# A change to a kernel

A Trainium2 kernel in Tile. Each change is traced through the code before it is run; then its result is given, and at the end why.

## The inputs

From the reference program:

~~~python
kernel_name = 'mk_prb_d2_jaxref_r4_7aa8d6'
~~~

The reference program's inputs, by name, type and shape:

~~~text
L0_attn_x: float32 [2, 2048, 256]
L0_attn_w_qkv: float32 [256, 768]
L0_attn_w_out: float32 [256, 256]
L0_ffn_w1: float32 [1024, 256]
L0_ffn_b1: float32 [1024]
L0_ffn_w2: float32 [256, 1024]
L0_ffn_b2: float32 [256]
L1_attn_time_mix_k: float32 [256]
L1_attn_time_mix_v: float32 [256]
L1_attn_time_mix_r: float32 [256]
L1_attn_W_k: float32 [256, 256]
L1_attn_W_v: float32 [256, 256]
L1_attn_W_r: float32 [256, 256]
L1_attn_W_o: float32 [256, 256]
L1_attn_time_decay: float32 [256]
L1_attn_time_first: float32 [256]
L1_ffn_router: float32 [256, 8]
L1_ffn_experts_gate: float32 [8, 256, 128]
L1_ffn_experts_up: float32 [8, 256, 128]
L1_ffn_experts_down: float32 [8, 128, 256]
L1_ffn_shared_gate: float32 [256, 256]
L1_ffn_shared_up: float32 [256, 256]
L1_ffn_shared_down: float32 [256, 256]
~~~

## The kernel

This version passes the check below. Parts that the changes do not touch are left out, as marked.

~~~python
from collections import deque
from contextlib import ExitStack
import numpy as np
import concourse.bass as bass
import concourse.tile as tile
from concourse import bass_isa, mybir
from concourse._compat import with_exitstack
from concourse.masks import make_identity
F32 = mybir.dt.float32
F32R = mybir.dt.float32r
F16 = mybir.dt.float16
I32 = mybir.dt.int32
U32 = mybir.dt.uint32
AF = mybir.ActivationFunctionType
ALU = mybir.AluOpType
AX = mybir.AxisListType
PSUM = bass.MemoryType.PSUM
DRAM = bass.MemoryType.DRAM
B, T, C = 2, 2048, 256
NH, HD = 16, 16
HID = 1024
NE = 8
ED = 128
P = 128
CH = 512
NT = CH // P
NCHUNK = B * T // CH
CT = 256
N2 = CT // P
CPB = T // CH
VW = NH * 17 + 15
EPS = 1e-5
NEG = -3.0e38
BOUND = 31.0
LAG = 2
PACE = 560.0
GROUPS = [(0, 4), (4, 7), (7, 8)]
PEQ = mybir.EngineType.PE
SPQ = mybir.EngineType.SP
INPUTS = [
# ... lines 41 to 46 left out
class Layer:
    def __init__(self, tc, io, out, ctx):
        self.tc, self.nc, self.io, self.out, self.ctx = tc, tc.nc, io, out, ctx
        self.V, self.S, self.G, self.PE = tc.nc.vector, tc.nc.scalar, tc.nc.gpsimd, tc.nc.tensor
        pool = lambda n, b, **k: ctx.enter_context(tc.tile_pool(name=n, bufs=b, **k))
        self.cp = pool("const", 1)
        self.sm = pool("small", 2)
        self.psS = pool("psS", 2, space=PSUM)
        self.psPV = pool("psPV", 1, space=PSUM)
        self.psM = pool("psM", 3, space=PSUM)
        self.dr = pool("dr", 1, space=DRAM)
    def mtile(self, name, dt=F32):
        n = CH if dt == F32 else 2 * CH
        return self.psM.tile([P, n], dt, tag="m", name=name)
    def const(self, name, shape, dt=F32):
        return self.cp.tile(shape, dt, tag=name, name=name)
    def setup(self):
        V, G, c, dr = self.V, self.G, self.const, self.dr
        self.id32 = c("id32", [P, P])
# ... lines 66 to 69 left out
        G.iota(self.iota, pattern=[[1, NE]], base=0, channel_multiplier=0, allow_small_or_imprecise_dtypes=True)
        self.iot = c("iot", [P, 40])
        G.iota(self.iot, pattern=[[1, 40]], base=0, channel_multiplier=0, allow_small_or_imprecise_dtypes=True)
# ... lines 73 to 77 left out
        self.xd = [dr.tile([CH, 2 * C], F16, name=f"xd{k}") for k in range(NCHUNK)]
        self.rd = [dr.tile([CH, C], F32, name=f"rd{k}") for k in range(NCHUNK)]
        self.x1d = [dr.tile([CH, C], F32, name=f"x1d{k}") for k in range(NCHUNK)]
        self.x2d = [dr.tile([CH, C], F32, name=f"x2d{k}") for k in range(NCHUNK)]
        self.cap = [CH * (b - a) for a, b in GROUPS]
        self.ntl = [-(-((2 * n + NE * (P - 1)) // P) // 2) * 2 for n in self.cap]
        self.xsd = [dr.tile([NE * (n + P), 2 * C], F16, name=f"xsd{k}") for k, n in enumerate(self.cap)]
        self.yd = [dr.tile([n * P, C], F32, name=f"yd{k}") for k, n in enumerate(self.ntl)]
    def col(self):
        self.nsc += 1
        return self.sc[:, self.nsc - 1 : self.nsc]
    def amax(self, i, src):
        V = self.V
        t = self.sm.tile([P, 1], F32, tag="am1", name="am1")
        V.tensor_reduce(t, src, AX.XY if len(src.shape) == 3 else AX.X, ALU.max, apply_absolute_value=True)
        V.tensor_tensor(self.am[:, i : i + 1], self.am[:, i : i + 1], t, ALU.max)
    def allmax(self, a, b):
        self.G.partition_all_reduce(self.amr[:, a:b], self.am[:, a:b], P, bass_isa.ReduceOp.absmax)
    def pow2(self, src):
        V = self.V
        e, r = self.col(), self.col()
        V.tensor_scalar(e, src, 1e-30, None, ALU.max)
        V.tensor_single_scalar(e.bitcast(I32), e.bitcast(I32), 0x7F800000, ALU.bitwise_and)
        V.reciprocal(r, e)
        return e, r
    def mulc(self, k, *xs):
        o = self.col()
        if len(xs) == 1:
            self.V.tensor_scalar(o, xs[0], k, None, ALU.mult)
        else:
            self.V.tensor_scalar(o, xs[0], xs[1], k, ALU.mult, ALU.mult)
            for x in xs[2:]:
                self.V.tensor_tensor(o, o, x, ALU.mult)
        return o
    def split(self, hi, lo, src, s, eng=None):
        if eng is self.S:
            self.S.activation(hi, src, AF.Copy, scale=s)
        elif eng is self.G:
            self.G.tensor_scalar(hi, src, s, 1.0, ALU.mult, ALU.mult)
        else:
            self.V.tensor_scalar(hi, src, s, None, ALU.mult)
        self.V.scalar_tensor_tensor(lo, src, s, hi, ALU.mult, ALU.subtract)
    def weights_a(self, st, p0):
        nc, V, S, G, PE, io, c = self.nc, self.V, self.S, self.G, self.PE, self.io, self.const
        w1 = st.tile([P, 8, C], F32, name="w1")
        nc.sync.dma_start(w1, io["L0_ffn_w1"].rearrange("(u p) d -> p u d", p=P))
        w2 = st.tile([P, 2, HID], F32, name="w2")
# ... lines 125 to 127 left out
        self.b2 = p0.tile([P, C], F32, name="b2")
        nc.sync.dma_start(self.b2, io["L0_ffn_b2"].partition_broadcast(P))
        wq = st.tile([P, 2, 3 * C], F32, name="wq")
        nc.sync.dma_start(wq, io["L0_attn_w_qkv"].rearrange("(u p) d -> p u d", p=P))
        id16 = st.tile([P, P], F16, name="id16")
        V.tensor_copy(id16, self.id32)
        s1 = st.tile([P, 8, C], F16, name="s1")
        S.activation(s1, w1, AF.Sign)
        s2 = st.tile([P, 2, HID], F16, name="s2")
        S.activation(s2, w2, AF.Sign)
        self.s1T = p0.tile([P, 2, HID], F16, name="s1T")
        self.s2T = p0.tile([P, 8, C], F16, name="s2T")
        for cc in range(2):
# ... lines 141 to 145 left out
        V.tensor_reduce(self.al1, w1, AX.X, ALU.add, apply_absolute_value=True)
        V.tensor_scalar(self.al1, self.al1, 1.0 / C, None, ALU.mult)
        al2 = c("al2", [P, 2])
        V.tensor_reduce(al2, w2, AX.X, ALU.add, apply_absolute_value=True)
# ... lines 150 to 162 left out
        self.sh = self.mulc(2.0**14, rh)
        V.tensor_scalar(al2, al2, self.mulc(2.0**-14 / HID, eh), None, ALU.mult)
        al2d = self.dr.tile([2, P], F32, name="al2d")
        nc.sync.dma_start(al2d.rearrange("u p -> p u"), al2)
        self.al2b = p0.tile([P, C], F32, name="al2b")
        nc.sync.dma_start(self.al2b, al2d.rearrange("u p -> (u p)").partition_broadcast(P))
        self.e0, self.r0 = self.pow2(self.amr[:, 2:3])
# ... lines 170 to 175 left out
    def weights_b(self, st):
        nc, V, S, G, PE, io, c = self.nc, self.V, self.S, self.G, self.PE, self.io, self.const
        wo = st.tile([P, 2, C], F32, name="wo")
# ... lines 179 to 186 left out
        W = {}
        for n in "kvro":
            W[n] = st.tile([P, 2, C], F32, name=f"W{n}")
# ... lines 190 to 192 left out
        gu = st.tile([P, NE + 2, 2, 2 * ED], F32, name="gu")
# ... lines 194 to 200 left out
        dn = st.tile([P, NE + 2, C], F32, name="dn")
# ... lines 202 to 206 left out
        om = self.sm.tile([P, 6], F32, tag="om", name="om")
# ... lines 208 to 222 left out
        self.ou = self.mulc(2.0**-17, self.e0, e1)
# ... lines 224 to 233 left out
        self.gts = self.mulc(2.0**-12, e3)
        e4, r4 = self.pow2(m(8))
        ws4 = self.mulc(2.0**11, r4)
        self.fu = self.mulc(2.0**-8, e3, e3, e4)
# ... lines 238 to 255 left out
        self.gu = c("guw", [P, NE + 2, 2, 2, 2 * ED], F16)
        self.dn = c("dnw", [P, NE + 2, 2, C], F16)
# ... lines 258 to 261 left out
    def layernorm(self, x, xn, name):
        V, G, wk = self.V, self.G, self.sm
        n = x.shape[1]
        st = wk.tile([P, n, 6], F32, tag="lnst", name=f"st{name}")
        mv = wk.tile([P, n, 2], F32, tag="lnmv", name=f"mv{name}")
        rs = wk.tile([P, n], F32, tag="lnrs", name=f"rs{name}")
# ... lines 268 to 272 left out
        for t in range(n):
            V.tensor_scalar(xn[:, t], x[:, t], mv[:, t, 0:1], rs[:, t : t + 1], ALU.subtract, ALU.mult)
    def halves(self, xhl, xn):
        self.S.copy(xhl[:, :, 0:C], xn)
        self.V.tensor_tensor(xhl[:, :, C:], xn, xhl[:, :, 0:C], ALU.subtract)
    def mm3(self, out, lh, ll, rh, rl, start, stop, **k):
        n = len(lh)
        seq = [(lh[i], rh[i]) for i in range(n)] + [(ll[i], rh[i]) for i in range(n)] + [(lh[i], rl[i]) for i in range(n)]
        for i, (a, b) in enumerate(seq):
            self.PE.matmul(out, a, b, start=start and i == 0, stop=stop and i == len(seq) - 1, **k)
    def prepare(self, c, xp):
        nc, V, G = self.nc, self.V, self.G
        x = xp.tile([P, NT, C], F32, tag="x", name=f"x{c}", bufs=3)
        nc.sync.dma_start(x, self.io["L0_attn_x"].flatten_outer_dims()[c * CH : (c + 1) * CH].rearrange("(t p) d -> p t d", p=P))
        xn = xp.tile([P, NT, C], F32, tag="xn", name=f"xn{c}", bufs=1)
        self.layernorm(x, xn, f"a{c}")
        xhl = xp.tile([P, NT, 2 * C], F16, tag="xhl", name=f"xhl{c}")
        self.halves(xhl, xn)
        xT = xp.tile([P, 4, CH], F16, tag="xT", name=f"xT{c}")
# ... lines 292 to 296 left out
        self.s0[c] = (x, xT, xp.tile([P, 8, 2, CH], F16, tag="h", name=f"h{c}"))
    def ffn_in(self, c, u, xp):
        S, PE = self.S, self.PE
        _, xT, h = self.s0[c]
        if u % 2 == 0:
            self.psh = self.psS.tile([P, 2, CH], F32, tag="s", name=f"psh{c}_{u}")
        ps = self.psh[:, u % 2]
        for k in range(4):
            PE.matmul(ps, self.s1T[:, k % 2, u * P : (u + 1) * P], xT[:, k], start=k == 0, stop=k == 3)
        hf = xp.tile([P, CH], F32, tag="hf", name=f"hf{c}_{u}", bufs=3)
        S.activation(hf, ps, AF.Gelu, bias=self.b1[:, u : u + 1], scale=self.al1[:, u : u + 1])
        self.split(h[:, u, 0], h[:, u, 1], hf, self.sh, self.G)
    def ffn_out(self, c, t, xp):
        V, G, PE = self.V, self.G, self.PE
        x, _, h = self.s0[c]
        ps = self.mtile(f"psr{c}_{t}")[:, 0:C]
        for u in range(8):
            for hl in range(2):
                PE.matmul(ps, h[:, u, hl, t * P : (t + 1) * P], self.s2T[:, u], start=u == 0 and hl == 0, stop=u == 7 and hl == 1)
        r = xp.tile([P, C], F32, tag="r", name=f"r{c}_{t}")
        V.tensor_tensor(r, ps, self.al2b, ALU.mult)
        G.tensor_tensor(r, r, x[:, t], ALU.add)
        self.nc.sync.dma_start(self.rd[c][t * P : (t + 1) * P], r)
    def stageA(self, c):
        nc, V, S, G, PE, wk = self.nc, self.V, self.S, self.G, self.PE, self.wk
        i = c % CPB
        ex = self.exact
        SD = F32 if ex else F16
        npk = 1 if ex else 2
        kTs, vs = [], []
        qT = [wk.tile([P, npk, CH], SD, tag="qT", name=f"qT{c}_{g}", bufs=6) for g in range(4)]
        xTs = {}
        def load(t):
            xTs[t] = wk.tile([P, 4, P], F16, tag="xTa", name=f"xTa{c}_{t}", bufs=2)
            nc.sync.dma_start_transpose(xTs[t], self.xd[c][t * P : (t + 1) * P])
        load(0)
        yield 0
        for t in range(NT):
# ... lines 335 to 338 left out
            kT = self.kv.tile([P, 4 * npk, P], SD, tag="kT", name=f"kT{nm}")
            v = self.kv.tile([P, VW], F32, tag="v", name=f"v{nm}")
# ... lines 341 to 352 left out
            ra = wk.tile([P, CH], F32, tag="ra", name=f"ra{nm}", bufs=1)
            rb = wk.tile([P, CH], F32, tag="rb", name=f"rb{nm}", bufs=1)
# ... lines 355 to 359 left out
            rot = wk.tile([P, CH], F32, tag="rot", name=f"rot{nm}", bufs=2)
# ... lines 361 to 366 left out
            else:
                S.activation(ra, rot, AF.Square)
                n2 = self.sm.tile([P, 2 * NH], F32, tag="n2", name=f"n2{nm}")
                V.tensor_reduce(n2, ra.rearrange("p (h e) -> p h e", e=16), AX.X, ALU.add)
                kr = self.sm.tile([P, NH], F32, tag="kr", name=f"kr{nm}")
# ... lines 372 to 384 left out
                bd = self.sm.tile([P, NH], F32, tag="bd", name=f"bd{nm}")
# ... lines 386 to 393 left out
        self.kTs[c], self.vs[c], self.qTs[c] = kTs, vs, qT
    def exact_rows(self, c, t, rq, rk, qT, kT, kTs):
        V, S, PE, wk = self.V, self.S, self.PE, self.wk
        nm = f"{c}_{t}"
# ... lines 398 to 401 left out
        V.tensor_copy(ks[:, :, 0:16], rk)
        def turn(src, dsts, w):
            ps = self.mtile(f"psx{nm}_{w}")
            for g in range(4):
                PE.transpose(ps[:, g * P : (g + 1) * P], src[:, 4 * g : 4 * g + 4, :].rearrange("p a b -> p (a b)"), self.id32)
            for g, dst in enumerate(dsts):
                V.tensor_copy(dst, ps[:, g * P : (g + 1) * P])
# ... lines 409 to 412 left out
        m = self.sm.tile([P, NH, CPB + 1], F32, tag="xm", name=f"xm{nm}")
        V.memset(m, NEG)
        for h in range(NH):
# ... lines 416 to 425 left out
            ra = wk.tile([P, P], F32, tag="ra", name=f"xd{nm}_{h}", bufs=1)
# ... lines 427 to 429 left out
        V.tensor_scalar(qs[:, :, 16:17], qs[:, :, 16:17], -1.0, None, ALU.mult)
        turn(qs, q, 2)
    def scores(self, c, g, j, a):
        V, S, G, PE, wk = self.V, self.S, self.G, self.PE, self.wk
        i, c0 = c % CPB, c - c % CPB
        qT, kT = self.qTs[c], self.kTs[c0 + j // NT][j % NT]
        q0 = max(0, j - i * NT) * P
        pr = 2 * g + a
        s = self.psS.tile([P, 2, CH], F32, tag="s", name=f"s{c}_{g}_{j}_{a}")
        for b in range(2):
            r, n, m = (slice(64 * a + 32 * b, 64 * a + 32 * b + 32), g, 0) if self.exact else (slice(64 * b, 64 * b + 64), pr, a)
            PE.matmul(s[:, b, q0:], kT[r, n, :], qT[g][r, m, q0:], start=True, stop=True)
        if self.exact and j >= i * NT:
            sd = s[:, :, q0 : q0 + P]
            V.tensor_tensor(sd, sd, self.maskT.unsqueeze(1).to_broadcast([P, 2, P]), ALU.add)
        p = wk.tile([P, 2, CH], F32, tag="p", name=f"p{c}_{g}_{j}_{a}", bufs=3)
        S.activation(p[:, :, q0:], s[:, :, q0:], AF.Exp)
        if j >= i * NT:
            pd = p[:, :, q0 : q0 + P]
            G.affine_select(pd, pd, pattern=[[0, 2], [1, P]], compare_op=ALU.is_ge, fill=0.0, base=0, channel_multiplier=-1)
        return p
    def weigh(self, c, g, j, a, p):
        V, PE, wk = self.V, self.PE, self.wk
        i, c0 = c % CPB, c - c % CPB
        nk = (i + 1) * NT
        v = self.vs[c0 + j // NT][j % NT]
        q0 = max(0, j - i * NT) * P
        if j == 0 and a == 0:
            self.pv = self.psPV.tile([P, CH], F32, tag="pv", name=f"pv{c}_{g}")
            if g == 0:
                self.o = wk.tile([P, NT, C], F32, tag="o", name=f"o{c}", bufs=1)
        pv, o = self.pv, self.o
        for b in range(2):
            h, r = 4 * g + 2 * a + b, 64 * a + 32 * b
            PE.matmul(pv[r : r + 32, q0:], v[:, 17 * h : 17 * h + 32], p[:, b, q0:], start=j == 0, stop=j == nk - 1, skip_group_check=True)
        if j < nk - 1 or a == 0:
            return
        oT = wk.tile([P, CH], F32, tag="oT", name=f"oT{c}_{g}", bufs=1)
        V.tensor_copy(oT, pv)
        ps = self.mtile(f"pso{c}_{g}")
        for t in range(NT):
            PE.transpose(ps[:, t * P : (t + 1) * P], oT[:, t * P : (t + 1) * P], self.id32)
        p4 = ps.rearrange("p (t h e) -> p t h e", t=NT, e=32)
        rc = self.sm.tile([P, NT, 4], F32, tag="rc", name=f"rc{c}_{g}")
        V.tensor_scalar(rc, p4[:, :, :, 16], 1e-30, None, ALU.max)
        V.reciprocal(rc, rc)
        for t in range(NT):
            V.tensor_tensor(
                o[:, t, 64 * g : 64 * g + 64].rearrange("p (h e) -> p h e", e=16), p4[:, t, :, 0:16],
                rc[:, t].unsqueeze(2).to_broadcast([P, 4, 16]), ALU.mult,
            )
    def stageC(self, c, o):
        nc, V, S, PE, wk = self.nc, self.V, self.S, self.PE, self.wk
        for t in range(NT):
            r = wk.tile([P, C], F32, tag="r0", name=f"r0{c}_{t}", bufs=2)
            nc.sync.dma_start(r, self.rd[c][t * P : (t + 1) * P])
            oT = wk.tile([P, 2, 2 * P], F16, tag="oTs", name=f"oTs{c}_{t}", bufs=1)
            ps = self.mtile(f"psoc{c}_{t}")
            for cc in range(2):
                PE.transpose(ps[:, cc * P : (cc + 1) * P], o[:, t, cc * P : (cc + 1) * P], self.id32)
            self.split(oT[:, 0], oT[:, 1], ps[:, 0:C], self.so, S)
            yield 250
            ps = self.mtile(f"psx1{c}_{t}")[:, 0:C]
            f = lambda hl: [oT[:, hl, cc * P : (cc + 1) * P] for cc in range(2)]
            w = lambda hl: [self.wo[:, hl, cc] for cc in range(2)]
            self.mm3(ps, f(0), f(1), w(0), w(1), True, True)
            V.scalar_tensor_tensor(r, ps, self.ou, r, ALU.mult, ALU.add)
            nc.sync.dma_start(self.x1d[c][t * P : (t + 1) * P], r)
            yield 650
    def stageD(self, c, hf):
        nc, V, S, G, PE, wk = self.nc, self.V, self.S, self.G, self.PE, self.wk
        first = c % CPB == 0 and hf == 0
        nm = f"{c}_{hf}"
        grp = next(k for k, (a, b) in enumerate(GROUPS) if a <= c < b)
        cap, SR = self.cap[grp], self.cap[grp] + P
        n0 = (c - GROUPS[grp][0]) * NT + hf * N2
        t2 = lambda tag, shape=(P, 2, CT), dt=F32, bufs=1: wk.tile(list(shape), dt, tag=tag, name=f"{tag}{nm}", bufs=bufs)
        small = lambda n, sh, dt=F32: self.sm.tile(sh, dt, tag=n, name=f"{n}{nm}")
        rows = slice(hf * CT, (hf + 1) * CT)
        x1 = t2("x1", (P, N2, C))
        nc.sync.dma_start(x1, self.x1d[c][rows].rearrange("(t p) d -> p t d", p=P))
        if n0 == 0:
            V.memset(self.cnt, 0.0)
        if first:
            V.memset(self.carry, 0.0)
            V.memset(self.carry[:, 0, :], NEG)
        yield 0
        xn = t2("xn2", (P, N2, C))
        self.layernorm(x1, xn, f"b{nm}")
        xhl = t2("xhl2", (P, N2, 2 * C), F16)
        self.halves(xhl, xn)
        xT = t2("xT2", (P, 4, CT), F16)
# ... lines 522 to 535 left out
        mx, pb, sm = small("rmx", [P, N2]), small("rpb", [P, N2, NE]), small("rsm", [P, N2])
# ... lines 537 to 544 left out
        m8, i8 = small("rm8", [P, N2, 8]), small("ri8", [P, N2, 8], U32)
        for t in range(N2):
            V.max(m8[:, t], pb[:, t])
            V.max_index(i8[:, t], m8[:, t], pb[:, t])
        tl = slice(n0, n0 + N2)
        ei, cf, rk = self.ei[:, tl], self.cf[:, tl], self.rk[:, tl]
        V.tensor_copy(ei, i8[:, :, 0:2])
        V.tensor_scalar(ei, ei, 7.0, None, ALU.min)
        V.tensor_copy(cf, m8[:, :, 0:2])
        oh = small("roh", [P, N2 * 2, NE])
        ef = ei.rearrange("p t k -> p (t k)").unsqueeze(2).to_broadcast([P, N2 * 2, NE])
        V.tensor_tensor(oh, self.iota.unsqueeze(1).to_broadcast([P, N2 * 2, NE]), ef, ALU.is_equal)
        oa = small("roa", [P, N2, NE], F16)
        o4 = oh.rearrange("p (t k) e -> p t k e", k=2)
        V.tensor_tensor(oa, o4[:, :, 0], o4[:, :, 1], ALU.add)
        yield 0
        ps = self.mtile(f"psrk{nm}")
        for m, mat in enumerate((self.below, self.ones)):
            PE.matmul(ps[:, m * N2 * NE : (m + 1) * N2 * NE], mat, oa.rearrange("p t e -> p (t e)"), start=True, stop=True)
        rr = small("rrr", [P, N2, NE])
        for t in range(N2):
            V.tensor_tensor(rr[:, t], ps[:, t * NE : (t + 1) * NE], self.cnt, ALU.add)
            V.tensor_tensor(self.cnt, self.cnt, ps[:, (N2 + t) * NE : (N2 + t + 1) * NE], ALU.add)
        for t in range(N2):
            V.tensor_tensor(o4[:, t], o4[:, t], rr[:, t].unsqueeze(1).to_broadcast([P, 2, NE]), ALU.mult)
        V.tensor_reduce(rk.rearrange("p t k -> p (t k)"), oh, AX.X, ALU.add)
        V.tensor_scalar(rk, rk, float(cap - 1), None, ALU.min)
        po = small("rpo", [P, N2 * 2], I32)
        V.scalar_tensor_tensor(po, ei.rearrange("p t k -> p (t k)"), float(SR), rk.rearrange("p t k -> p (t k)"), ALU.mult, ALU.add)
        for t in range(N2):
            for k in range(2):
                G.indirect_dma_start(self.xsd[grp], bass.IndirectOffsetOnAxis(ap=po[:, 2 * t + k : 2 * t + k + 1], axis=0), xhl[:, t], None)
# ... lines 577 to 582 left out
        for m, (n, dst) in enumerate((("k", kS), ("v", vS), ("r", eR))):
            ms = wk.tile([P, 2, 2, CT], F16, tag="ms", name=f"ms{nm}{n}", bufs=2)
            mf = wk.tile([P, 2, CT], F32, tag="so", name=f"mf{nm}{n}", bufs=1)
# ... lines 586 to 606 left out
        po = Pt[:, :, 0:CT]
# ... lines 608 to 617 left out
        S.activation(sn, sn, AF.Exp, scale=-1.0)
# ... lines 619 to 625 left out
        S.activation(d1, d1, AF.Exp, scale=-1.0)
# ... lines 627 to 649 left out
        th = t2("kS")
        S.activation(f(th), pg[0], AF.Tanh, scale=self.gts)
# ... lines 652 to 654 left out
        hT = t2("ms", (P, 2, 2, CT), F16, 2)
# ... lines 656 to 658 left out
        for t in range(N2):
            tok = slice(t * P, (t + 1) * P)
            a = acc[:, t * C : (t + 1) * C]
            self.mm3(a, [hT[:, 0, u, tok] for u in range(2)], [hT[:, 1, u, tok] for u in range(2)], [self.dn[:, NE + u, 0] for u in range(2)], [self.dn[:, NE + u, 1] for u in range(2)], t == 0, False, skip_group_check=True)
            self.mm3(a, [yh[:, u, tok] for u in range(2)], [yl[:, u, tok] for u in range(2)], [self.wyo[:, 0, u] for u in range(2)], [self.wyo[:, 1, u] for u in range(2)], False, True, skip_group_check=True)
        V.scalar_tensor_tensor(f(xn), acc, self.fu, f(x1), ALU.mult, ALU.add)
        nc.sync.dma_start(self.x2d[c][rows].rearrange("(t p) d -> p t d", p=P), xn)
        yield 2600
    def stageE(self, grp):
        nc, V, S, G, PE, wk = self.nc, self.V, self.S, self.G, self.PE, self.wk
        cap, SR, ntl = self.cap[grp], self.cap[grp] + P, self.ntl[grp]
        nt = cap // P
        one = lambda n, sh, dt=F32: self.cp.tile(sh, dt, tag=n, name=f"{n}{grp}{self.exact}")
# ... lines 672 to 687 left out
        of, oi = one("eof", [P, 40]), one("eoi", [P, 40], I32)
# ... lines 689 to 700 left out
        _, at = nc.values_load_multi_w_load_instructions(ti[0:1, 0:NE], engines=[SPQ], min_val=0, max_val=NE * SR - P)
# ... lines 702 to 705 left out
        ei = self.ei[:, 0:nt].rearrange("p t k -> p (t k)")
# ... lines 707 to 711 left out
        cf = one(f"ecf{grp}", [P, nt * 2])
        V.tensor_copy(cf, self.cf[:, 0:nt].rearrange("p t k -> p (t k)"))
        yield 0
        xs = {}
        def load(i):
            if i % 8 == 0:
                n = min(8, ntl - i)
                _, self.off = nc.values_load_multi_w_load_instructions(oi[0:1, i : i + n], engines=[SPQ], min_val=0, max_val=NE * SR - P)
            xs[i] = wk.tile([P, 4, P], F16, tag="xe", name=f"xe{grp}_{i}", bufs=4)
            nc.sync.dma_start_transpose(xs[i], self.xsd[grp][bass.ds(self.off[i % 8], P), :])
# ... lines 722 to 724 left out
        hs = None
        for i in range(0, ntl + 2, 2):
            if i < ntl:
# ... lines 728 to 733 left out
                ps = self.mtile(f"pse{grp}_{i}")
                p4 = ps.rearrange("p (t k n) -> p t k n", t=2, k=2)
                ids = [self.eid[(i + t) % 8] for t in range(2)]
                for t in range(2):
                    x = xs.pop(i + t)
                    for k in range(2):
                        w = lambda hl: [self.gu[:, bass.ds(ids[t], 1), hl, cc, k * ED : (k + 1) * ED].rearrange("p a b -> p (a b)") for cc in range(2)]
                        self.mm3(p4[:, t, k], w(0), w(1), [x[:, cc] for cc in range(2)], [x[:, 2 + cc] for cc in range(2)], True, True)
                th = wk.tile([P, 2, P], F32, tag="eth", name=f"eth{grp}_{i}", bufs=2)
                S.activation(th, p4[:, :, 0], AF.Tanh, scale=self.gts)
                V.scalar_tensor_tensor(th, th, 1.0, p4[:, :, 0], ALU.add, ALU.mult)
                V.tensor_tensor(th, th, p4[:, :, 1], ALU.mult)
                hT = wk.tile([P, 2, 2 * P], F16, tag="ehT", name=f"ehT{grp}_{i}", bufs=2)
                self.split(hT[:, 0], hT[:, 1], th.rearrange("p a b -> p (a b)"), 2.0**-26, S)
                yield 1400
            if hs is not None:
                j, hp, idp = hs
                ps = self.mtile(f"psy{grp}_{j}")
                for t in range(2):
                    tok = slice(t * P, (t + 1) * P)
                    w = lambda hl: self.dn[:, bass.ds(idp[t], 1), hl].rearrange("p a b -> p (a b)")
                    self.mm3(ps[:, t * C : (t + 1) * C], [hp[:, 0, tok]], [hp[:, 1, tok]], [w(0)], [w(1)], True, True)
                ys = wk.tile([P, 2, C], F32, tag="ys", name=f"ys{grp}_{j}", bufs=2)
                S.activation(ys.rearrange("p a b -> p (a b)"), ps, AF.Copy, scale=self.fu)
                nc.sync.dma_start(self.yd[grp][j * P : (j + 2) * P].rearrange("(t p) d -> p t d", p=P), ys)
                yield 650
            hs = (i, hT, ids)
        for n in range(nt):
            c, r = GROUPS[grp][0] + n // NT, (n % NT) * P
            x2 = wk.tile([P, C], F32, tag="x2", name=f"x2{grp}_{n}", bufs=2)
            nc.sync.dma_start(x2, self.x2d[c][r : r + P])
            ys = []
            for k in range(2):
                y = wk.tile([P, C], F32, tag=f"yg{k}", name=f"yg{k}{grp}_{n}", bufs=1)
# ... lines 768 to 774 left out
    def run(self):
        tc, nc, V, G = self.tc, self.nc, self.V, self.G
        self.setup()
        self.s0 = {}
        with tc.tile_pool(name="p0", bufs=1) as p0, tc.tile_pool(name="xp", bufs=2) as xp:
            with tc.tile_pool(name="wsta", bufs=1) as st:
                self.weights_a(st, p0)
                self.prepare(0, xp)
            with tc.tile_pool(name="wstb", bufs=1) as st:
# ... lines 784 to 799 left out
        self.cnt = c("cnt", [P, NE])
# ... lines 801 to 804 left out
        self.ones = c("ones", [P, P], F16)
        V.memset(self.ones, 1.0)
        self.below = c("below", [P, P], F16)
        G.affine_select(self.below, self.ones, pattern=[[1, P]], compare_op=ALU.is_ge, fill=0.0, base=-1, channel_multiplier=-1)
        nt = max(self.cap) // P
        self.ei, self.cf, self.rk = c("ei", [P, nt, 2]), c("cf", [P, nt, 2]), c("rk", [P, nt, 2])
# ... lines 811 to 815 left out
        self.wk = self.ctx.enter_context(tc.tile_pool(name="work", bufs=1))
        self.kv = self.ctx.enter_context(tc.tile_pool(name="kv", bufs=T // P))
        self.body(False)
        bm = self.sm.tile([P, NH], F32, name="bm")
        G.partition_all_reduce(bm, self.bmax, P, bass_isa.ReduceOp.max)
        flag = self.sm.tile([P, 1], F32, name="flag")
        V.tensor_reduce(flag, bm, AX.X, ALU.max)
        V.tensor_single_scalar(flag, flag, 8 * BOUND, ALU.is_le)
        fi = self.sm.tile([P, 1], I32, name="fi")
# ... lines 825 to 837 left out
    def body(self, exact):
        self.exact = exact
        self.kTs, self.vs, self.qTs = {}, {}, {}
        for _ in self.stageA(0):
            pass
        rest, side = deque(), deque()
        nxt = None
        def step():
# ... lines 846 to 853 left out
            if r is None:
                q.popleft()
                return 0
            return r
        def weigh(c, g, j, a, p):
            self.weigh(c, g, j, a, p)
            if g == 3 and a == 1 and j == (c % CPB + 1) * NT - 1:
                rest.append(self.stageC(c, self.o))
                rest.extend(self.stageD(c, h) for h in range(2))
                for k, (_, b) in enumerate(GROUPS):
                    if b == c + 1:
                        rest.append(k)
        self.turn = 0
        late, credit = [], 0.0
        for c in range(NCHUNK):
            nk = (c % CPB + 1) * NT
            units = [(g, j, a) for g in range(4) for j in range(nk) for a in range(2)]
            last = (c + 1) % CPB == 0
            first = len(units) - 2 * nk + 12 if last else 2
            steps = 17 if exact else 18
            nxt = self.stageA(c + 1) if c + 1 < NCHUNK else None
            done = 0
            for n, (g, j, a) in enumerate(units):
                late.append((c, g, j, a, self.scores(c, g, j, a)))
                if len(late) > LAG:
                    weigh(*late.pop(0))
                if nxt is not None and n >= first:
# ... lines 881 to 899 left out
def emit(ctx: ExitStack, tc: tile.TileContext, io, out):
    Layer(tc, io, out, ctx).run()
def rope_tables():
    inv = (np.float32(1.0) / np.float32(10000.0) ** (np.arange(0, HD, 2, dtype=np.float32) / np.float32(HD))).astype(np.float32)
    f = np.outer(np.arange(T, dtype=np.float32), inv).astype(np.float32)
    cos, sin = np.cos(f), np.sin(f)
    t = np.zeros((2, T, HD), np.float32)
    t[0, :, 0::2] = cos
    t[0, :, 1::2] = cos
    t[1, :, 0::2] = -sin
    t[1, :, 1::2] = sin
    return t
def kernel(**inputs):
    import concourse.bacc as bacc
    from concourse.bass_utils import run_bass_kernel_spmd
    nc = bacc.Bacc("TRN2", target_bir_lowering=False, num_devices=1)
    arrays = {n: np.ascontiguousarray(inputs[n]) for n in INPUTS}
    arrays["tables"] = rope_tables()
    io = {n: nc.dram_tensor(f"in_{n}", a.shape, mybir.dt.from_np(a.dtype), kind="ExternalInput").ap() for n, a in arrays.items()}
    out = nc.dram_tensor("out", (B, T, C), F32, kind="ExternalOutput").ap()
    with tile.TileContext(nc) as tc:
        emit(tc, io, out)
    r = run_bass_kernel_spmd(nc, [{f"in_{n}": a for n, a in arrays.items()}], core_ids=[0])
    return r.results[0]["out"]
~~~

## The check

Each version is built for the chip and then run in the instruction-level simulator with its race detector on. The run must end, and the outputs must be finite and agree with the reference within bounds. A version can fail by a data race, a semaphore race, a deadlock, NaN or inf, wrong values, a read of memory that it has not written, or a refusal by the build. The simulator fills memory that was never written with NaN and refuses most reads of bytes that still belong to an earlier tile. Tile gives a tile its slot at its first write; tiles of one tag take their slots in the order in which the code first writes them, while other ready work may be reordered; a deadlock over slots is found when the kernel is built.

## Change 1, to the kernel above

~~~diff
--- before.py
+++ after.py
@@ -34,7 +34,8 @@
 BOUND = 31.0
 LAG = 2
 PACE = 560.0
-GROUPS = [(0, 4), (4, 7), (7, 8)]
+GROUPS = [(0, 4), (4, 7)]
+BLOCKS = [(c, 0, NT) for c in range(NCHUNK - 1)] + [(NCHUNK - 1, 0, N2), (NCHUNK - 1, N2, N2)]
 PEQ = mybir.EngineType.PE
 SPQ = mybir.EngineType.SP
 INPUTS = [
@@ -429,85 +430,96 @@
         V.tensor_reduce(qs[:, :, 16:17], m, AX.X, ALU.max)
         V.tensor_scalar(qs[:, :, 16:17], qs[:, :, 16:17], -1.0, None, ALU.mult)
         turn(qs, q, 2)
-    def scores(self, c, g, j, a):
+    def slot(self, b, nh):
+        return b if nh == 2 else b % 2 * 2 + b // 2
+    def scores(self, blk, g, j, a):
         V, S, G, PE, wk = self.V, self.S, self.G, self.PE, self.wk
-        i, c0 = c % CPB, c - c % CPB
-        qT, kT = self.qTs[c], self.kTs[c0 + j // NT][j % NT]
-        q0 = max(0, j - i * NT) * P
-        pr = 2 * g + a
-        s = self.psS.tile([P, 2, CH], F32, tag="s", name=f"s{c}_{g}_{j}_{a}")
-        for b in range(2):
-            r, n, m = (slice(64 * a + 32 * b, 64 * a + 32 * b + 32), g, 0) if self.exact else (slice(64 * b, 64 * b + 64), pr, a)
-            PE.matmul(s[:, b, q0:], kT[r, n, :], qT[g][r, m, q0:], start=True, stop=True)
-        if self.exact and j >= i * NT:
+        c, t0, nq = blk
+        c0, f0 = c - c % CPB, (c % CPB) * NT + t0
+        kT = self.kTs[c0 + j // NT][j % NT]
+        q0, qw, nh = max(0, j - f0) * P, nq * P, 2 * NT // nq
+        s = self.psS.tile([P, nh, qw], F32, tag="s", name=f"s{c}_{t0}_{g}_{j}_{a}")
+        for b in range(nh):
+            h = nh * a + b
+            r, n, m = (slice(32 * h, 32 * h + 32), g, 0) if self.exact else (slice(64 * (h % 2), 64 * (h % 2) + 64), 2 * g + h // 2, h // 2)
+            PE.matmul(s[:, self.slot(b, nh), q0:], kT[r, n, :], self.qTs[c][g][r, m, t0 * P + q0 : t0 * P + qw], start=True, stop=True)
+        if self.exact and j >= f0:
             sd = s[:, :, q0 : q0 + P]
-            V.tensor_tensor(sd, sd, self.maskT.unsqueeze(1).to_broadcast([P, 2, P]), ALU.add)
-        p = wk.tile([P, 2, CH], F32, tag="p", name=f"p{c}_{g}_{j}_{a}", bufs=3)
+            V.tensor_tensor(sd, sd, self.maskT.unsqueeze(1).to_broadcast([P, nh, P]), ALU.add)
+        p = wk.tile([P, nh, qw], F32, tag="p", name=f"p{c}_{t0}_{g}_{j}_{a}", bufs=3)
         S.activation(p[:, :, q0:], s[:, :, q0:], AF.Exp)
-        if j >= i * NT:
+        if j >= f0:
             pd = p[:, :, q0 : q0 + P]
-            G.affine_select(pd, pd, pattern=[[0, 2], [1, P]], compare_op=ALU.is_ge, fill=0.0, base=0, channel_multiplier=-1)
+            G.affine_select(pd, pd, pattern=[[0, nh], [1, P]], compare_op=ALU.is_ge, fill=0.0, base=0, channel_multiplier=-1)
         return p
-    def weigh(self, c, g, j, a, p):
+    def weigh(self, blk, g, j, a, p):
         V, PE, wk = self.V, self.PE, self.wk
-        i, c0 = c % CPB, c - c % CPB
-        nk = (i + 1) * NT
+        c, t0, nq = blk
+        c0, f0 = c - c % CPB, (c % CPB) * NT + t0
+        nk, q0, qw, nh = f0 + nq, max(0, j - f0) * P, nq * P, 2 * NT // nq
         v = self.vs[c0 + j // NT][j % NT]
-        q0 = max(0, j - i * NT) * P
         if j == 0 and a == 0:
-            self.pv = self.psPV.tile([P, CH], F32, tag="pv", name=f"pv{c}_{g}")
+            self.pv = self.psPV.tile([P, CH], F32, tag="pv", name=f"pv{c}_{t0}_{g}")
             if g == 0:
-                self.o = wk.tile([P, NT, C], F32, tag="o", name=f"o{c}", bufs=1)
+                self.o = wk.tile([P, nq, C], F32, tag="o", name=f"o{c}_{t0}", bufs=1)
         pv, o = self.pv, self.o
-        for b in range(2):
-            h, r = 4 * g + 2 * a + b, 64 * a + 32 * b
-            PE.matmul(pv[r : r + 32, q0:], v[:, 17 * h : 17 * h + 32], p[:, b, q0:], start=j == 0, stop=j == nk - 1, skip_group_check=True)
-        if j < nk - 1 or a == 0:
+        for b in range(nh):
+            k = nh * a + b
+            h, r = 4 * g + k, 32 * k
+            PE.matmul(pv[r : r + 32, q0:qw], v[:, 17 * h : 17 * h + 32], p[:, self.slot(b, nh), q0:], start=j == 0, stop=j == nk - 1, skip_group_check=True)
+        if j < nk - 1 or nh * (a + 1) < 4:
             return
-        oT = wk.tile([P, CH], F32, tag="oT", name=f"oT{c}_{g}", bufs=1)
-        V.tensor_copy(oT, pv)
-        ps = self.mtile(f"pso{c}_{g}")
-        for t in range(NT):
+        oT = wk.tile([P, CH], F32, tag="oT", name=f"oT{c}_{t0}_{g}", bufs=1)
+        V.tensor_copy(oT[:, 0:qw], pv[:, 0:qw])
+        ps = self.mtile(f"pso{c}_{t0}_{g}")
+        for t in range(nq):
             PE.transpose(ps[:, t * P : (t + 1) * P], oT[:, t * P : (t + 1) * P], self.id32)
-        p4 = ps.rearrange("p (t h e) -> p t h e", t=NT, e=32)
-        rc = self.sm.tile([P, NT, 4], F32, tag="rc", name=f"rc{c}_{g}")
+        p4 = ps[:, 0:qw].rearrange("p (t h e) -> p t h e", t=nq, e=32)
+        rc = self.sm.tile([P, nq, 4], F32, tag="rc", name=f"rc{c}_{t0}_{g}")
         V.tensor_scalar(rc, p4[:, :, :, 16], 1e-30, None, ALU.max)
         V.reciprocal(rc, rc)
-        for t in range(NT):
+        for t in range(nq):
             V.tensor_tensor(
                 o[:, t, 64 * g : 64 * g + 64].rearrange("p (h e) -> p h e", e=16), p4[:, t, :, 0:16],
                 rc[:, t].unsqueeze(2).to_broadcast([P, 4, 16]), ALU.mult,
             )
-    def stageC(self, c, o):
+    def stageC(self, blk, o):
         nc, V, S, PE, wk = self.nc, self.V, self.S, self.PE, self.wk
-        for t in range(NT):
-            r = wk.tile([P, C], F32, tag="r0", name=f"r0{c}_{t}", bufs=2)
-            nc.sync.dma_start(r, self.rd[c][t * P : (t + 1) * P])
-            oT = wk.tile([P, 2, 2 * P], F16, tag="oTs", name=f"oTs{c}_{t}", bufs=1)
-            ps = self.mtile(f"psoc{c}_{t}")
+        c, t0, nq = blk
+        if nq < NT:
+            x1 = self.x1[c, t0 // N2] = wk.tile([P, N2, C], F32, tag="x1", name=f"x1{c}_{t0}", bufs=1)
+        for t in range(nq):
+            rows = slice((t0 + t) * P, (t0 + t + 1) * P)
+            r = wk.tile([P, C], F32, tag="r0", name=f"r0{c}_{t0}_{t}", bufs=2)
+            nc.sync.dma_start(r, self.rd[c][rows])
+            oT = wk.tile([P, 2, 2 * P], F16, tag="oTs", name=f"oTs{c}_{t0}_{t}", bufs=1)
+            ps = self.mtile(f"psoc{c}_{t0}_{t}")
             for cc in range(2):
                 PE.transpose(ps[:, cc * P : (cc + 1) * P], o[:, t, cc * P : (cc + 1) * P], self.id32)
             self.split(oT[:, 0], oT[:, 1], ps[:, 0:C], self.so, S)
             yield 250
-            ps = self.mtile(f"psx1{c}_{t}")[:, 0:C]
+            ps = self.mtile(f"psx1{c}_{t0}_{t}")[:, 0:C]
             f = lambda hl: [oT[:, hl, cc * P : (cc + 1) * P] for cc in range(2)]
             w = lambda hl: [self.wo[:, hl, cc] for cc in range(2)]
             self.mm3(ps, f(0), f(1), w(0), w(1), True, True)
-            V.scalar_tensor_tensor(r, ps, self.ou, r, ALU.mult, ALU.add)
-            nc.sync.dma_start(self.x1d[c][t * P : (t + 1) * P], r)
+            V.scalar_tensor_tensor(x1[:, t] if nq < NT else r, ps, self.ou, r, ALU.mult, ALU.add)
+            if nq == NT:
+                nc.sync.dma_start(self.x1d[c][rows], r)
             yield 650
     def stageD(self, c, hf):
         nc, V, S, G, PE, wk = self.nc, self.V, self.S, self.G, self.PE, self.wk
         first = c % CPB == 0 and hf == 0
         nm = f"{c}_{hf}"
-        grp = next(k for k, (a, b) in enumerate(GROUPS) if a <= c < b)
-        cap, SR = self.cap[grp], self.cap[grp] + P
-        n0 = (c - GROUPS[grp][0]) * NT + hf * N2
+        grp = next((k for k, (a, b) in enumerate(GROUPS) if a <= c < b), None)
+        n0 = 0 if grp is None else (c - GROUPS[grp][0]) * NT + hf * N2
         t2 = lambda tag, shape=(P, 2, CT), dt=F32, bufs=1: wk.tile(list(shape), dt, tag=tag, name=f"{tag}{nm}", bufs=bufs)
         small = lambda n, sh, dt=F32: self.sm.tile(sh, dt, tag=n, name=f"{n}{nm}")
         rows = slice(hf * CT, (hf + 1) * CT)
-        x1 = t2("x1", (P, N2, C))
-        nc.sync.dma_start(x1, self.x1d[c][rows].rearrange("(t p) d -> p t d", p=P))
+        if (c, hf) in self.x1:
+            x1 = self.x1[c, hf]
+        else:
+            x1 = t2("x1", (P, N2, C))
+            nc.sync.dma_start(x1, self.x1d[c][rows].rearrange("(t p) d -> p t d", p=P))
         if n0 == 0:
             V.memset(self.cnt, 0.0)
         if first:
@@ -547,7 +559,7 @@
             V.max(m8[:, t], pb[:, t])
             V.max_index(i8[:, t], m8[:, t], pb[:, t])
         tl = slice(n0, n0 + N2)
-        ei, cf, rk = self.ei[:, tl], self.cf[:, tl], self.rk[:, tl]
+        ei, cf = self.ei[:, tl], self.cf[:, tl]
         V.tensor_copy(ei, i8[:, :, 0:2])
         V.tensor_scalar(ei, ei, 7.0, None, ALU.min)
         V.tensor_copy(cf, m8[:, :, 0:2])
@@ -558,22 +570,26 @@
         o4 = oh.rearrange("p (t k) e -> p t k e", k=2)
         V.tensor_tensor(oa, o4[:, :, 0], o4[:, :, 1], ALU.add)
         yield 0
-        ps = self.mtile(f"psrk{nm}")
-        for m, mat in enumerate((self.below, self.ones)):
-            PE.matmul(ps[:, m * N2 * NE : (m + 1) * N2 * NE], mat, oa.rearrange("p t e -> p (t e)"), start=True, stop=True)
-        rr = small("rrr", [P, N2, NE])
-        for t in range(N2):
-            V.tensor_tensor(rr[:, t], ps[:, t * NE : (t + 1) * NE], self.cnt, ALU.add)
-            V.tensor_tensor(self.cnt, self.cnt, ps[:, (N2 + t) * NE : (N2 + t + 1) * NE], ALU.add)
-        for t in range(N2):
-            V.tensor_tensor(o4[:, t], o4[:, t], rr[:, t].unsqueeze(1).to_broadcast([P, 2, NE]), ALU.mult)
-        V.tensor_reduce(rk.rearrange("p t k -> p (t k)"), oh, AX.X, ALU.add)
-        V.tensor_scalar(rk, rk, float(cap - 1), None, ALU.min)
-        po = small("rpo", [P, N2 * 2], I32)
-        V.scalar_tensor_tensor(po, ei.rearrange("p t k -> p (t k)"), float(SR), rk.rearrange("p t k -> p (t k)"), ALU.mult, ALU.add)
-        for t in range(N2):
-            for k in range(2):
-                G.indirect_dma_start(self.xsd[grp], bass.IndirectOffsetOnAxis(ap=po[:, 2 * t + k : 2 * t + k + 1], axis=0), xhl[:, t], None)
+        if grp is None:
+            cw = small("rcw", [P, N2, NE])
+            for t in range(N2):
+                V.tensor_tensor(o4[:, t], o4[:, t], m8[:, t, 0:2].unsqueeze(2).to_broadcast([P, 2, NE]), ALU.mult)
+            V.tensor_tensor(cw, o4[:, :, 0], o4[:, :, 1], ALU.add)
+            xe = [xT[:, :, t * P : (t + 1) * P] for t in range(N2)]
+            xo = xn
+            for e in range(NE):
+                ids = [e, e]
+                th = self.expert_in(f"{nm}_{e}", xe, ids, [cw[:, t, e : e + 1] for t in range(N2)])
+                yield 1300
+                hT = self.expert_turn(f"{nm}_{e}", th)
+                yield 250
+                ps = self.expert_out(f"{nm}_{e}", hT, ids)
+                f = lambda x: x.rearrange("p a b -> p (a b)")
+                V.scalar_tensor_tensor(f(xo), ps, self.fu, f(x1 if e == 0 else xo), ALU.mult, ALU.add)
+                yield 650
+            x1 = xo
+        else:
+            self.dispatch(grp, nm, n0, oa, o4, xhl)
         yield 100
         prev = x32[:, :, 0:CT]
         df = t2("d1")
@@ -664,6 +680,63 @@
         V.scalar_tensor_tensor(f(xn), acc, self.fu, f(x1), ALU.mult, ALU.add)
         nc.sync.dma_start(self.x2d[c][rows].rearrange("(t p) d -> p t d", p=P), xn)
         yield 2600
+    def expert_in(self, nm, xs, ids, coef=None):
+        V, S, wk = self.V, self.S, self.wk
+        ps = self.mtile(f"pse{nm}")
+        p4 = ps.rearrange("p (t k n) -> p t k n", t=2, k=2)
+        for t in range(2):
+            w = lambda hl: [self.expert(self.gu, ids[t])[:, hl, cc] for cc in range(2)]
+            self.mm3(ps[:, t * C : (t + 1) * C], [xs[t][:, cc] for cc in range(2)], [xs[t][:, 2 + cc] for cc in range(2)], w(0), w(1), True, True)
+        th = wk.tile([P, 2, P], F32, tag="eth", name=f"eth{nm}", bufs=2)
+        S.activation(th, p4[:, :, 0], AF.Tanh, scale=self.gts)
+        V.scalar_tensor_tensor(th, th, 1.0, p4[:, :, 0], ALU.add, ALU.mult)
+        if coef is None:
+            V.tensor_tensor(th, th, p4[:, :, 1], ALU.mult)
+        else:
+            for t in range(2):
+                V.scalar_tensor_tensor(th[:, t], th[:, t], coef[t], p4[:, t, 1], ALU.mult, ALU.mult)
+        return th
+    def expert(self, w, i):
+        if isinstance(i, int):
+            return w[:, i]
+        x = w[:, bass.ds(i, 1)]
+        return x.rearrange("p e a b c -> p (e a) b c") if len(x.shape) == 5 else x.rearrange("p e a b -> p (e a) b")
+    def expert_turn(self, nm, th):
+        ps = self.mtile(f"pth{nm}")
+        for t in range(2):
+            self.PE.transpose(ps[:, t * P : (t + 1) * P], th[:, t], self.id32)
+        hT = self.wk.tile([P, 2, 2 * P], F16, tag="ehT", name=f"ehT{nm}", bufs=2)
+        self.split(hT[:, 0], hT[:, 1], ps[:, 0 : 2 * P], 2.0**-26, self.S)
+        return hT
+    def expert_out(self, nm, hT, ids):
+        ps = self.mtile(f"psy{nm}")
+        for t in range(2):
+            tok = slice(t * P, (t + 1) * P)
+            w = lambda hl: [self.expert(self.dn, ids[t])[:, hl]]
+            self.mm3(ps[:, t * C : (t + 1) * C], [hT[:, 0, tok]], [hT[:, 1, tok]], w(0), w(1), True, True)
+        return ps
+    def dispatch(self, grp, nm, n0, oa, o4, xhl):
+        V, G, PE = self.V, self.G, self.PE
+        cap, SR = self.cap[grp], self.cap[grp] + P
+        tl = slice(n0, n0 + N2)
+        ei, rk = self.ei[:, tl], self.rk[:, tl]
+        small = lambda n, sh, dt=F32: self.sm.tile(sh, dt, tag=n, name=f"{n}{nm}")
+        ps = self.mtile(f"psrk{nm}")
+        for m, mat in enumerate((self.below, self.ones)):
+            PE.matmul(ps[:, m * N2 * NE : (m + 1) * N2 * NE], mat, oa.rearrange("p t e -> p (t e)"), start=True, stop=True)
+        rr = small("rrr", [P, N2, NE])
+        for t in range(N2):
+            V.tensor_tensor(rr[:, t], ps[:, t * NE : (t + 1) * NE], self.cnt, ALU.add)
+            V.tensor_tensor(self.cnt, self.cnt, ps[:, (N2 + t) * NE : (N2 + t + 1) * NE], ALU.add)
+        for t in range(N2):
+            V.tensor_tensor(o4[:, t], o4[:, t], rr[:, t].unsqueeze(1).to_broadcast([P, 2, NE]), ALU.mult)
+        V.tensor_reduce(rk.rearrange("p t k -> p (t k)"), o4.rearrange("p t k e -> p (t k) e"), AX.X, ALU.add)
+        V.tensor_scalar(rk, rk, float(cap - 1), None, ALU.min)
+        po = small("rpo", [P, N2 * 2], I32)
+        V.scalar_tensor_tensor(po, ei.rearrange("p t k -> p (t k)"), float(SR), rk.rearrange("p t k -> p (t k)"), ALU.mult, ALU.add)
+        for t in range(N2):
+            for k in range(2):
+                G.indirect_dma_start(self.xsd[grp], bass.IndirectOffsetOnAxis(ap=po[:, 2 * t + k : 2 * t + k + 1], axis=0), xhl[:, t], None)
     def stageE(self, grp):
         nc, V, S, G, PE, wk = self.nc, self.V, self.S, self.G, self.PE, self.wk
         cap, SR, ntl = self.cap[grp], self.cap[grp] + P, self.ntl[grp]
@@ -731,33 +804,19 @@
                 for k in (i + 2, i + 3):
                     if k < ntl:
                         load(k)
-                ps = self.mtile(f"pse{grp}_{i}")
-                p4 = ps.rearrange("p (t k n) -> p t k n", t=2, k=2)
                 ids = [self.eid[(i + t) % 8] for t in range(2)]
-                for t in range(2):
-                    x = xs.pop(i + t)
-                    for k in range(2):
-                        w = lambda hl: [self.gu[:, bass.ds(ids[t], 1), hl, cc, k * ED : (k + 1) * ED].rearrange("p a b -> p (a b)") for cc in range(2)]
-                        self.mm3(p4[:, t, k], w(0), w(1), [x[:, cc] for cc in range(2)], [x[:, 2 + cc] for cc in range(2)], True, True)
-                th = wk.tile([P, 2, P], F32, tag="eth", name=f"eth{grp}_{i}", bufs=2)
-                S.activation(th, p4[:, :, 0], AF.Tanh, scale=self.gts)
-                V.scalar_tensor_tensor(th, th, 1.0, p4[:, :, 0], ALU.add, ALU.mult)
-                V.tensor_tensor(th, th, p4[:, :, 1], ALU.mult)
-                hT = wk.tile([P, 2, 2 * P], F16, tag="ehT", name=f"ehT{grp}_{i}", bufs=2)
-                self.split(hT[:, 0], hT[:, 1], th.rearrange("p a b -> p (a b)"), 2.0**-26, S)
+                th = self.expert_in(f"{grp}_{i}", [xs.pop(i), xs.pop(i + 1)], ids)
                 yield 1400
             if hs is not None:
-                j, hp, idp = hs
-                ps = self.mtile(f"psy{grp}_{j}")
-                for t in range(2):
-                    tok = slice(t * P, (t + 1) * P)
-                    w = lambda hl: self.dn[:, bass.ds(idp[t], 1), hl].rearrange("p a b -> p (a b)")
-                    self.mm3(ps[:, t * C : (t + 1) * C], [hp[:, 0, tok]], [hp[:, 1, tok]], [w(0)], [w(1)], True, True)
+                j, tp, idp = hs
+                hT = self.expert_turn(f"{grp}_{j}", tp)
+                yield 250
+                ps = self.expert_out(f"{grp}_{j}", hT, idp)
                 ys = wk.tile([P, 2, C], F32, tag="ys", name=f"ys{grp}_{j}", bufs=2)
                 S.activation(ys.rearrange("p a b -> p (a b)"), ps, AF.Copy, scale=self.fu)
                 nc.sync.dma_start(self.yd[grp][j * P : (j + 2) * P].rearrange("(t p) d -> p t d", p=P), ys)
                 yield 650
-            hs = (i, hT, ids)
+            hs = (i, th, ids)
         for n in range(nt):
             c, r = GROUPS[grp][0] + n // NT, (n % NT) * P
             x2 = wk.tile([P, C], F32, tag="x2", name=f"x2{grp}_{n}", bufs=2)
@@ -855,26 +914,28 @@
                 q.popleft()
                 return 0
             return r
-        def weigh(c, g, j, a, p):
-            self.weigh(c, g, j, a, p)
-            if g == 3 and a == 1 and j == (c % CPB + 1) * NT - 1:
-                rest.append(self.stageC(c, self.o))
-                rest.extend(self.stageD(c, h) for h in range(2))
+        def weigh(blk, g, j, a, p):
+            self.weigh(blk, g, j, a, p)
+            c, t0, nq = blk
+            if g == 3 and (a + 1) * (2 * NT // nq) == 4 and j == (c % CPB) * NT + t0 + nq - 1:
+                rest.append(self.stageC(blk, self.o))
+                rest.extend(self.stageD(c, h) for h in range(t0 // N2, (t0 + nq) // N2))
                 for k, (_, b) in enumerate(GROUPS):
                     if b == c + 1:
                         rest.append(k)
-        self.turn = 0
+        self.turn, self.x1 = 0, {}
         late, credit = [], 0.0
-        for c in range(NCHUNK):
-            nk = (c % CPB + 1) * NT
-            units = [(g, j, a) for g in range(4) for j in range(nk) for a in range(2)]
+        for blk in [(c, 0, NT) for c in range(NCHUNK)] if exact else BLOCKS:
+            c, t0, nq = blk
+            nk = (c % CPB) * NT + t0 + nq
+            units = [(g, j, a) for g in range(4) for j in range(nk) for a in range(nq // 2)]
             last = (c + 1) % CPB == 0
             first = len(units) - 2 * nk + 12 if last else 2
-            steps = 17 if exact else 18
+            steps = 18
             nxt = self.stageA(c + 1) if c + 1 < NCHUNK else None
             done = 0
             for n, (g, j, a) in enumerate(units):
-                late.append((c, g, j, a, self.scores(c, g, j, a)))
+                late.append((blk, g, j, a, self.scores(blk, g, j, a)))
                 if len(late) > LAG:
                     weigh(*late.pop(0))
                 if nxt is not None and n >= first:
~~~

### Trace

1. The hunks in order.
- Constants: `GROUPS` loses `(7, 8)`, and `BLOCKS` splits chunk 7 into `(7, 0, 2)` and `(7, 2, 2)`.
- `slot`, `scores`, `weigh`: block shapes, PSUM tags `s` and `pv`, work tags `p`, `o`, `oT`, and q column ranges.
- `stageC`: for half blocks the result goes to an SBUF tile of tag `x1`, kept in `self.x1`, instead of `x1d`.
- `stageD`: `grp` may be None, `x1` may come from `self.x1`, and chunk 7 gets a dense loop over 8 experts. The ranking and scatter move to `dispatch`.
- New helpers `expert_in`, `expert`, `expert_turn`, `expert_out`, using tags `m`, `eth`, `ehT`.
- `stageE`: uses the helpers; `th` now lives across an iteration in place of `hT`.
- `body`: iterates over blocks, appends C and D per block, and resets `self.x1`.

2. Does the new score tile keep within its banks? With nq=2, `nh = 2 * NT // nq` = 4 and `qw` = 256, so the tile is 4*256*4 = 4096 bytes, two banks, as `[P, 2, CH]` was. `slot` maps b=0,1,2,3 to 0,2,1,3. Slots 0 and 1 are bank 0, slots 2 and 3 bank 1. Rows are `64 * (h % 2)`, so even b uses the row tile at 0 and bank 0, and odd b uses the row tile at 64 and bank 1. The Trainium skill, page "PSUM — Partial Sum Buffer", says that writes of different row tiles of one tiling mode into one bank × quadrant collide. Here they never share a bank. The two groups in one bank are single matmuls with start and stop, so cleared bits lose nothing.

3. Are the q and k indices right? Block (7,0,2): f0 = 12, nk = 14, j runs 0..13; j=0 gives q0=0, j=12 gives q0=0 with the mask, j=13 gives q0=128 and q columns 128:256. Block (7,2,2): f0 = 14, nk = 16; j=15 gives q columns 384:512. Page index `2 * g + h // 2` ends at 7 of 8. For nq=4, h=2a+b gives h%2=b and h//2=a, the former indices; in exact mode 32h equals 64a+32b. These close.

4. Does `weigh` finish properly? For nh=4 and a=0, `nh * (a + 1) < 4` is false, so it continues after j = nk-1. Heads write quadrants 0, 32, 64, 96 of the `pv` bank with `start=j == 0`, each clearing only its quadrant. `pv[:, 0:qw]` covers the written columns, and `ps[:, 0:qw]` splits as 2*4*32 = 256. The last v column is 17*15+32 = 287 = `VW`. Correct.

5. Could `o` with bufs=1 stall? `o7_2` is first written at the end of g=0 in the second block, about 18 units in. `stageC((7,0,2))` must have read `o7_0`. Whether it is emitted by then depends on the pacing lines, which are left out. Three `m` slots would be pinned only if two more head groups passed first. This remains possible but unshown.

6. Is `x1` safe? The rest queue receives C(7,0), D(7,0), C(7,2), D(7,1). The key is `t0 // N2`, 0 then 1, which equals hf. C writes `x1[:, t]` for t = 0, 1, both rows of `[P, N2, C]`, before D reads them. For other chunks, and for exact mode, the `x1d` write under `if nq == NT` stays. This closes provided the queue runs in order, as `q.popleft()` suggests; the rest of `step` is left out.

7. Are the expert helpers sound? `expert_in` puts tokens on partitions, with x as the stationary operand and `[P, 256]` of `gu` moving; each t writes 256 columns, and both fit one 512-column bank. `p4[:, t, 0]` and `p4[:, t, 1]` are the two 128-column halves, as the former k index. `coef[t]` is a `[P, 1]` fp32 scalar, and each instruction has one PSUM tensor input. `expert_turn` transposes th to the hidden-by-token form which `expert_out` uses as lhsT. The factor coef enters linearly after the tanh. The sum starts from x1 at e=0 and then from xo, so x1 + all expert terms is in `xn`.

8. Does `eth` with bufs=2 deadlock? `stageE` has th_i and th_{i+2} live after its second `expert_in`. If D's `expert_in` comes next, its tanh waits for the release of th_i. That release needs only PE transposes into another `m` slot; D pins one of three. It can proceed as reorderable work. No cycle follows.

9. Shared routing buffers: n0 = 0 for both halves of chunk 7, so `self.ei[:, 0:2]` and `self.cf[:, 0:2]` are written. `stageE(1)` copies cf before `yield 0`, and chunk 7 wrote those same columns from n0 = 0 before the change. Tile orders the accesses as emitted.

10. Who writes the final output of chunk 7? D ends with `V.scalar_tensor_tensor(f(xn), acc, self.fu, f(x1), ALU.mult, ALU.add)` and, unchanged, `nc.sync.dma_start(self.x2d[c][rows]..., xn)`. This target is a DRAM scratch tile, for grp None too. The printed reader of `x2d` is the combine in `stageE`: `c, r = GROUPS[grp][0] + n // NT, (n % NT) * P` and `nc.sync.dma_start(x2, self.x2d[c][r : r + P])`.

11. Run that combine. Group 0: nt = 16, c = 0..3. Group 1: nt = 12, c = 4..6. Formerly group 2 had nt = 4, c = 7. Now `for k, (_, b) in enumerate(GROUPS)` with `b == c + 1` matches only c=3 and c=6. No `stageE` covers c=7, in the exact body either. The combine's tail is partly left out, but it is untouched and works on groups' chunks. No hunk adds a store to `self.out`.

12. Could another unprinted line store chunk 7? Such a line would be unchanged, and in the former code the chunk's result was complete only after the group 2 combine. A store elsewhere would have bypassed the expert sum. So rows 1536..2047 of batch 1 in `out` stay unwritten, and the stated fill of such memory is NaN. The x2d[7] bytes hold a right result that nothing forwards.

13. Weighing. The block attention, the bank mapping and the dense experts hold by hand. The `o` pacing is a possible deadlock over hidden lines. Certain on every schedule is the missing store of the last 512 rows of `out`: a finite check on the output should meet NaN there.

Verdict before the run: it produces NaN or inf (chance of passing: 4 in 100).

### Result

The version produced NaN or inf.

~~~text
output 0 (2, 2048, 256): relative error nan (under 2e-2 is asked for); farthest at (1, 1536, 0): nan for -0.2421412169933319; 131072 of 1048576 elements are not finite
~~~

## Trying a fix

Steps 10 to 12 found this. The message's 131072 elements are 512 rows of 256, starting at (1, 1536, 0): chunk 7's rows of `out`. A repair must let `stageD` store those finished rows when `grp` is None.

~~~diff
--- before.py
+++ after.py
@@ -80,5 +80,5 @@
         self.rd = [dr.tile([CH, C], F32, name=f"rd{k}") for k in range(NCHUNK)]
         self.x1d = [dr.tile([CH, C], F32, name=f"x1d{k}") for k in range(NCHUNK)]
-        self.x2d = [dr.tile([CH, C], F32, name=f"x2d{k}") for k in range(NCHUNK)]
+        self.x2d = [dr.tile([CH, C], F32, name=f"x2d{k}") for k in range(NCHUNK - 1)]
         self.cap = [CH * (b - a) for a, b in GROUPS]
         self.ntl = [-(-((2 * n + NE * (P - 1)) // P) // 2) * 2 for n in self.cap]
@@ -679,5 +679,7 @@
             self.mm3(a, [yh[:, u, tok] for u in range(2)], [yl[:, u, tok] for u in range(2)], [self.wyo[:, 0, u] for u in range(2)], [self.wyo[:, 1, u] for u in range(2)], False, True, skip_group_check=True)
         V.scalar_tensor_tensor(f(xn), acc, self.fu, f(x1), ALU.mult, ALU.add)
-        nc.sync.dma_start(self.x2d[c][rows].rearrange("(t p) d -> p t d", p=P), xn)
+        s0 = (c % CPB) * CH + hf * CT
+        dst = self.out[c // CPB, s0 : s0 + CT, :] if grp is None else self.x2d[c][rows]
+        nc.sync.dma_start(dst.rearrange("(t p) d -> p t d", p=P), xn)
         yield 2600
     def expert_in(self, nm, xs, ids, coef=None):
~~~

For c = 7 the halves start at rows 1536 and 1792 of batch 1, 256 rows each, so all 512 missing rows are written from `xn`, which already holds the residual, experts and shared terms. The `x2d` list loses the tile that nothing would write. The remaining risk is a value error in the dense experts that the NaN hid, or a left-out line that handles `out` or `xn` otherwise. Chance of passing: 85 in 100.

The patched version passed the check.

The run passed, so chunk 7's rows now reach `out` with finite values inside the bounds; the patched version was not run on a chip. The patch cures the fault and gives up no part of the change. The first hunk, which drops the `x2d` tile that nothing would write any more, was not tested alone, so its need is not proven. The forecast's "nothing would write" holds on the printed lines.

## Why change 1 failed

The rule is that an output row holds a result only if some instruction that runs stores it there; a right value in DRAM scratch counts for nothing without a reader. It follows from the code and from the check's NaN fill.

Before the change the same store to `x2d` was harmless, because group 2's `stageE` read those rows and finished them. The combine's last lines, with its output store, are left out, but the extent of the NaNs agrees with this.

By the code a chip would be harmed too (not run), since nothing writes those output rows, whatever they held before.

The trace in hindsight. The forecast before the first run was right. Steps 10 and 11 decided it, by following the last store to a reader that no longer runs for chunk 7; step 12 gave the row range. Step 5 left a possible stall over `o` to the hidden pacing lines, and step 8 argued the `eth` slots by hand; the run reached its outputs, so neither deadlocks in this build. Step 6 rested partly on the left-out part of `step`, and steps 11 and 12 on the left-out tail of the combine. The patched version passed with the last store redirected and one unused scratch tile dropped, which supports the hand checks of the blocks, score slots and dense experts in steps 2 to 7, for the path that the run took.

To carry over. When a change takes part of the data out of a later stage, list everything that stage did for it, the final output store included, and find for each output row the instruction that now writes it.
